# A change to a kernel

A Trainium2 kernel in raw Bass. Each change is traced through the code before it is run; then its result is given, and at the end why.

## The inputs

From the reference program:

~~~python
kernel_name = 'mk_gnn_resnorm_d1_gnn_r8_3a8f78'
_drawn_inputs = setup_inputs
def setup_inputs(seed: int=0):
    np.random.seed(seed)
    _w = jnp.asarray
    def _rec_inputs():
        import jax
        import jax.numpy as jnp
        _gk = jax.random.key(seed)
        x = -8.776e-05 + 1 * jax.random.normal(jax.random.fold_in(_gk, 1), (6250, 256), jnp.float32)
        _s = jax.random.randint(jax.random.fold_in(_gk, 2), (100000,), 0, 6250, jnp.int32)
        _d = jax.random.randint(jax.random.fold_in(_gk, 3), (100000,), 0, 6250, jnp.int32)
        _loop = jnp.arange(6250, dtype=jnp.int32)
        src = jnp.concatenate([_s, _d, _loop])
        dst = jnp.concatenate([_d, _s, _loop])
        _o = jnp.argsort(dst, stable=True)
        src = src[_o]
        dst = dst[_o]
        edge_type_16 = jax.random.randint(jax.random.fold_in(_gk, 12), (206250,), 0, 16, jnp.int32)
        edge_weight1 = jax.random.uniform(jax.random.fold_in(_gk, 13), (206250, 1), jnp.float32, 0.0, 0.999998)
        return (x, src, dst, edge_type_16, edge_weight1)
    x, src, dst, edge_type_16, edge_weight1 = _rec_inputs()
    def _L0_gnn_setup():
        import jax, jax.numpy as jnp
        import numpy as np
        N_NODES = 2500
        N_EDGES = 40000
        NUM_RELS = 16
        IN_FEAT = 256
        OUT_FEAT = 256
        key = jax.random.key(seed)
        k_h, k_w, k_n, k_s, k_d, k_r = jax.random.split(key, 6)
        h = jax.random.normal(k_h, (N_NODES, IN_FEAT), dtype=jnp.float32)
        weight = jax.random.normal(k_w, (NUM_RELS, IN_FEAT, OUT_FEAT), dtype=jnp.float32)
        norm = jax.random.uniform(k_n, (N_EDGES, 1), dtype=jnp.float32)
        src = jax.random.randint(k_s, (N_EDGES,), 0, N_NODES, dtype=jnp.int32)
        dst = jax.random.randint(k_d, (N_EDGES,), 0, N_NODES, dtype=jnp.int32)
        rel_type = jax.random.randint(k_r, (N_EDGES,), 0, NUM_RELS, dtype=jnp.int32)
        return {'h': h, 'weight': weight, 'norm': norm, 'src': src, 'dst': dst, 'rel_type': rel_type}
    _L0_gnn_all = _L0_gnn_setup()
    _L0_gnn_in = {k: v for k, v in _L0_gnn_all.items() if k in ('weight',)}
    del _L0_gnn_all
    return {'x': x, 'src': src, 'dst': dst, 'edge_type_16': edge_type_16, 'edge_weight1': edge_weight1, 'L0_gnn_weight': _L0_gnn_in['weight']}
def setup_inputs(seed=0):
    import zlib
    import numpy as np
    out = dict(_drawn_inputs(seed))
    spreads = {}
    factors = {}
    for name, (base, spread) in spreads.items():
        noise = np.random.default_rng([zlib.crc32(name.encode()), seed]).standard_normal(out[name].shape)
        drawn = base * np.exp(spread * noise) if base else spread * noise
        out[name] = jnp.asarray(drawn.astype(out[name].dtype))
    for name, factor in factors.items():
        out[name] = (out[name] * factor).astype(out[name].dtype)
    return out
~~~

## The kernel

This version passes the check below. Parts that the changes do not touch are left out, as marked.

~~~python
from collections import namedtuple
from contextlib import ExitStack
from itertools import count
from math import ceil, sqrt
import concourse.bass as bass
from concourse import mybir
ALU = mybir.AluOpType
ACT = mybir.ActivationFunctionType
AX_X = mybir.AxisListType.X
F32 = mybir.dt.float32
F32R = mybir.dt.float32r
I32 = mybir.dt.int32
P = 128
EPS = 1e-5
SB = 128
UNIT = 1
SPREAD = 3.9
def windows(nodes, edges):
    degree = edges / nodes
    sigma = sqrt(degree)
    tiles = ceil((degree * SB + SPREAD * sigma * sqrt(SB)) / P)
    spans = []
# ... lines 23 to 30 left out
    return found
def part_windows(degree, nodes, tiles):
    sigma = sqrt(degree)
    found = []
    for j in range(tiles):
        hit = [b for b in range(nodes)
               if max(0, degree * b - SPREAD * sigma * sqrt(b)) // P <= j
               <= min(tiles - 1, (degree * (b + 1) + SPREAD * sigma * sqrt(b + 1) + P - 1) // P)]
        if hit:
            found.append((hit[0], hit[-1] + 1))
    return found
Step = namedtuple("Step", "row column first end parts")
def build(nc, x, src, dst, rel, norm, weight, out):
    N, F = x.shape
    E = src.shape[0]
    R = weight.shape[0]
    KH = F // P
    NB = ceil(N / SB)
    LAST = N - (NB - 1) * SB
    WIN = windows(N, E)
    CT = len(WIN)
    CE = CT * P
    GN = 512 // R
    GROUPS = SB // GN
    OPEN = 2
    RING = 11
    WIDE_FROM, WIDE = 2, 17
    PARTS = ceil(N / GN)
    PT = 10
    BT = GROUPS * PT
    PART_EDGES = PT * P
    SHARED = 6
    DEGREE = E / N
    WMAX = max(end - first for first, end in WIN) * R
    SROW = 330
    SROWS = E // SROW
    SP = 125
    SC = SROWS // SP
    PACK = 125
    BOUNDS = PARTS - GROUPS
    HALF = BOUNDS // 2
    FIRST_AT, TOTAL_AT = 16, 212
    PAD_DST = 1 << 19
# ... lines 74 to 88 left out
    LAST_TILES = len([1 for step in plan[NB - 1] if step.row >= BT - PT and step.column < BT])
    length = [len(steps) for steps in plan] + [BT, BT]
# ... lines 91 to 93 left out
    for n, (b, step) in enumerate(flat):
        row_done[b, step.row] = n
        for part, _, _ in step.parts:
# ... lines 97 to 107 left out
    EVAC_LAG = 4
    LOWER_LAG = 9
    SLOTS = 3
    CONVERT, TURN, COPY, KEYS = range(4)
    FIRST_PREPARE = (14, 15, 16, 17)
    SECOND_PREPARE = (1, 2, 4, 6)
    PREPARE = (18, 21, 26, 31)
    AHEAD = 2
    SEEK_ROW, SEEK_GATHER, SEEK_EDGE, SEEK_TURN, SEEK_TABLE, SEEK_COUNTS, SEEK_COPY = 2, 8, 10, 9, 11, 12, 13
    WEIGHTS_AT = {12 + n * 23 // R: n for n in range(R)}
    WEIGHTS_BEFORE = 2
    SURE = 8
    CONFIRM = 3
    PRODUCT_FROM = 8
    NORM_AT = 10
    ENDED_AT, TOTAL_STEP, FLAG_AT = 12, 14, 18
    def products_at(b, t):
        if b == NB - 1:
            return 2 if PRODUCT_FROM <= t < PRODUCT_FROM + KH * R // 2 else 0
        def upto(t):
            return 0 if t < PRODUCT_FROM else ceil(KH * R * (t - PRODUCT_FROM + 1) / (length[b] - PRODUCT_FROM))
        return upto(t) - upto(t - 1)
    DIRECT = 4
    ET = 125
    NT = E // ET
    NR = 125
    NN = N // NR
    assert NT * ET == E and NN * NR == N and KH * P == F and ET <= P
    acc = nc.dram_tensor("acc", [N, F], F32, kind="Internal").ap()
    packed = nc.dram_tensor("packed", [4, E + PART_EDGES], I32, kind="Internal").ap()
    norm_i = norm.rearrange("e a -> (e a)").bitcast(I32)
    with ExitStack() as ctx:
        def sb(name, shape, dt=F32):
            return ctx.enter_context(nc.sbuf_tensor(name, shape, dt))
        fast = ExitStack()
        def sbf(name, shape, dt=F32):
            return fast.enter_context(nc.sbuf_tensor(name, shape, dt))
        def sem(name):
            return ctx.enter_context(nc.semaphore(name))
# ... lines 147 to 149 left out
        eps_col = sb("eps_col", [P, 1])
# ... lines 151 to 182 left out
        col_iota = sb("col_iota", [P, WMAX])
        rows = sb("rows", [P, BT, F])
        spread = sb("spread", [P, RING, WMAX])
        xr = sb("xr", [P, F])
        direct_idx = sb("direct_idx", [P, DIRECT], I32)
        z_rows = sb("z_rows", [P, 3, F])
        z, z_own, z_out = (z_rows[:, n, :] for n in range(3))
        z_stat = sb("z_stat", [P, 6])
        z_mv = sb("z_mv", [P, 2])
        z_std = sb("z_std", [P, 1])
        z_rstd = sb("z_rstd", [P, 1])
        flag_f = sb("flag_f", [1, 1])
        flag_i = sb("flag_i", [1, 1], I32)
        w_raw = sb("w_raw", [P, 2, KH, F])
        w_parts = sbf("w_parts", [P, R, KH, 2, F], F32R)
        a_hi = sbf("a_hi", [P, 2, KH, R, SB], F32R)
        a_lo = sbf("a_lo", [P, 2, KH, R, SB], F32R)
        fast.close()
        w_sb = sb("w_sb", [P, R, KH, F])
        g_src = sb("g_src", [P, 1], I32)
        g_dst = sb("g_dst", [P, 1], I32)
        g_rel = sb("g_rel", [P, 1], I32)
        g_norm = sb("g_norm", [P, 1])
        g_dstf = sb("g_dstf", [P, 1])
        g_relf = sb("g_relf", [P, 1])
        g_dstw = sb("g_dstw", [P, P])
# ... lines 209 to 224 left out
        ps_a = ctx.enter_context(nc.psum_tensor("ps_a", [P, OPEN, KH, GN * R], F32))
        ps_m = ctx.enter_context(nc.psum_tensor("ps_m", [P, 512], F32))
        ps_i = ctx.enter_context(nc.psum_tensor("ps_i", [P, 512], F32))
        ps_z = ctx.enter_context(nc.psum_tensor("ps_z", [P, 2, 512], F32))
# ... lines 229 to 234 left out
        fit = SC * BOUNDS // WMAX
        assert WIDE - RING <= fit + 2 * KH * F // WMAX
        def spread_at(n):
            later = slot_of[n] - RING
            if later < 0:
                return spread[:, slot_of[n], :]
            if later < fit:
                return over_below[:, later * WMAX:later * WMAX + WMAX]
            return over_w_raw[:, (later - fit) * WMAX:(later - fit) * WMAX + WMAX]
        hit_cmp = z_rows.rearrange("p n f -> p (n f)")[:, 0:2 * SROW].rearrange("p (q e) -> p q e", q=2)
        ps_f = ps_m[:, 256:512]
        iota = ps_i[:, 0:WMAX]
        ps_t = ps_m[:, 0:KH * P].rearrange("p (k e) -> p k e", k=KH)
        ps_d = ps_z[:, 1, 0:P]
        ps_r = ps_a[:, :, 0, :]
        ps_s = ps_z[:, 0, 0:F]
        general_weights_in = sem("general_weights_in")
        constants_made = sem("constants_made")
        acc_filled = sem("acc_filled")
# ... lines 254 to 288 left out
        edges_converted = sem("edges_converted")
        edges_turned = sem("edges_turned")
        edges_copied = sem("edges_copied")
        keys_made = sem("keys_made")
        spreads_made = sem("spreads_made")
        tiles_summed = sem("tiles_summed")
        a_upper_made = sem("a_upper_made")
        products_made = sem("products_made")
        own_rows_in = sem("own_rows_in")
        residual_added = sem("residual_added")
        upper_added = sem("upper_added")
        variance_steps = sem("variance_steps")
        deviation_made = sem("deviation_made")
        rows_normalised = sem("rows_normalised")
        rows_out = sem("rows_out")
        seek_steps = sem("seek_steps")
        flag_steps = sem("flag_steps")
        blocks_counted = sem("blocks_counted")
        count_ended = sem("count_ended")
# ... lines 308 to 311 left out
        columns_made = sem("columns_made")
# ... lines 313 to 315 left out
        a_lower_made = sem("a_lower_made")
# ... lines 317 to 320 left out
        G = slice(0, ET)
        def wait(eng, s, b, per, more):
            if b * per + more > 0:
                eng.wait_ge(s, b * per + more)
        def blocks(eng, one):
            for k in range(NB + 2):
                one(k, k < NB, 1 <= k <= NB, 2 <= k)
        def signals(n):
            return ends_before[n] + 1 if n >= 0 else 0
        def prepared(b, t, step):
            if b == 0:
                return [1] if t == FIRST_PREPARE[step] else []
            found = [2] if b == 1 and t == SECOND_PREPARE[step] else []
            if t == PREPARE[step] and 3 <= b + AHEAD < NB:
                found.append(b + AHEAD)
            return found
        evacuated_at = {}
        for part, n in closes.items():
            evacuated_at.setdefault(n, []).append(part)
        def columns(b):
            return CT if b == 0 else BT
        def own_tiles(b):
            return [step.row for step in plan[b] if step.column < BT]
        def pair(row):
            return row // PT * (SURE // 2) + row % PT // 2
        def is_late(b, row):
            return row % PT >= SURE or (b == 0 and row == CT - 1)
        upto, so_far = {}, {}
        for b in range(NB):
# ... lines 350 to 354 left out
        def arrives(b, row):
            return late_in[row // PT] if is_late(b, row) else rows_in[pair(row)]
        def arrival(b, row):
            if is_late(b, row):
                return late_in[row // PT], 16 if row == CT - 1 else 32
            return rows_in[pair(row)], upto[b, row]
        def fast_sync(sp):
            def load_edges(b):
                for s in range(GROUPS):
                    n = GROUPS * (b - 1) + s
                    first = sp.value_load(first_i[0:1, n:n + 1], min_val=0, max_val=E)
                    sp.dma_start(raw[PT * s:PT * s + PT, :, :],
                                 packed[:, bass.ds(first, PART_EDGES)].rearrange("a (j p) -> j a p", p=P)).then_inc(
                                     edges_in, 16)
            def raw_left(b):
                sp.wait_ge(edges_converted, b)
                sp.wait_ge(edges_turned, b)
            def load_weights(n):
                if n >= 2:
                    sp.wait_ge(w_lower_made, n - 1)
                sp.dma_start(w_raw[:, n % 2, :, :], weight[n, :, :].rearrange("(k p) n -> p k n", p=P)).then_inc(
                    weights_in[n % 2], 16)
# ... lines 377 to 380 left out
            sp.dma_start(sample_i[0:SP, :], dst.rearrange("(p c e) -> p c e", c=SC, e=SROW)[:, :, 0],
                         allow_slow_non_contiguous=True).then_inc(samples_in, 16)
            sp.dma_start(xr[:, :], x[0:SB, :]).then_inc(own_rows_in, 16)
            for n in range(WEIGHTS_BEFORE):
                load_weights(n)
# ... lines 386 to 394 left out
            load_edges(3)
            for b in range(1, NB):
                if b + 3 < NB:
                    raw_left(b + 3)
                    load_edges(b + 3)
                sp.wait_ge(rows_normalised, b)
                rows_of = min(SB, N - b * SB)
                sp.dma_start(out[(b - 1) * SB:b * SB, :], z_out[:, :]).then_inc(rows_out, 16)
                sp.dma_start(xr[0:rows_of, :], x[b * SB:b * SB + rows_of, :]).then_inc(own_rows_in, 16)
            sp.wait_ge(rows_normalised, NB)
            EVEN = LAST // 16 * 16
            sp.dma_start(out[(NB - 1) * SB:N - LAST + EVEN, :], z_out[0:EVEN, :]).then_inc(rows_out, 16)
            sp.dma_start(out[N - LAST + EVEN:N, :], z_out[EVEN:LAST, :]).then_inc(rows_out, 16)
            flag = uncounted(sp)
            sp.wait_ge(rows_out, (NB + 1) * 16)
            return flag
        def fast_pool(pool):
            pool.memset(ident[:, :], 0.0).then_inc(constants_made, 1)
            pool.iota(bound_row[:, :], [[GN, BOUNDS]], base=SB, channel_multiplier=0,
                      allow_small_or_imprecise_dtypes=True).then_inc(constants_made, 1)
            pool.iota(bound_col[:, :], [[GN * HALF, 2]], base=SB, channel_multiplier=GN,
                      allow_small_or_imprecise_dtypes=True).then_inc(constants_made, 1)
            pool.wait_ge(constants_made, 3)
            pool.affine_select(out=ident[:, :], in_=ident[:, :], compare_op=ALU.not_equal, fill=1.0,
# ... lines 419 to 430 left out
            def gather(b, row, arrived):
                index = direct_idx[:, row:row + 1] if b == 0 and row < DIRECT else idx[:, b % SLOTS, row:row + 1]
                pool.indirect_dma_start(rows[:, row, :], None, x,
                                        bass.IndirectOffsetOnAxis(ap=index, axis=0)).then_inc(arrived, 16)
            def confirm(s):
                pool.wait_ge(late_in[s], gathered[s])
                pool.sem_inc(optional_rows_in, 1)
            def buffer_left(b, row):
                used = [row_done[b - 1, r] for r in ([row, row + 1] if row % PT == SURE else [row]) if (b - 1, r) in row_done]
                if used:
                    pool.wait_ge(tiles_summed, signals(max(used)))
# ... lines 442 to 478 left out
        def fast_vector(dve):
            seek_step = count(1)
            key_step = count(1)
            def done(ins):
                ins.then_inc(seek_steps, 1)
                dve.wait_ge(seek_steps, next(seek_step))
            def seek_samples():
                dve.wait_ge(samples_in, 16)
                done(dve.tensor_copy(sample[0:SP, :], sample_i[0:SP, :]))
                for c in range(SC):
                    dve.tensor_scalar(below[0:SP, c, :], bound_row[0:SP, :], sample[0:SP, c:c + 1], None,
                                      ALU.is_gt).then_inc(samples_compared, 1)
            B = slice(0, HALF)
            def seek_row():
                dve.wait_ge(samples_counted, 1)
                done(dve.tensor_scalar(hit_row[B, :], ps_f[B, 0:2], -1.0, 0.0, ALU.add, ALU.max))
                dve.tensor_copy(hit_row_i[B, :], hit_row[B, :]).then_inc(hit_row_made, 1)
            def seek_edge():
                dve.wait_ge(hit_row_in, 32)
                for q in range(2):
                    done(dve.tensor_scalar(hit_cmp[B, q, :], hit_dst[B, q, :], bound_col[B, q:q + 1], None, ALU.is_lt))
                    done(dve.reduce_sum(hit_cnt[B, q:q + 1], hit_cmp[B, q, :], axis=AX_X))
                dve.scalar_tensor_tensor(out=first_edge[B, :], in0=hit_row[B, :], scalar=float(SROW),
                                         in1=hit_cnt[B, :], op0=ALU.mult, op1=ALU.add).then_inc(first_edge_made, 1)
            def seek_table():
                dve.wait_ge(first_edge_turned, 2)
# ... lines 505 to 507 left out
                done(dve.tensor_scalar(first_near[0:1, :], first_tile[0:1, :], float(-(1 << 23)), None, ALU.add))
                dve.tensor_scalar(first_i[0:1, :], first_near[0:1, :], float(P), None, ALU.mult).then_inc(
                    first_edges_ready, 1)
                done(dve.tensor_tensor(tiles_row[0:1, 0:BOUNDS - 1], first_near[0:1, 1:BOUNDS],
# ... lines 512 to 515 left out
            def seek_copy():
                later = sorted({step.column: step for step in plan[2]}.items())
                for column, step in later:
                    dve.memset(win_base[:, column:column + 1], float(step.first * R - 1)).then_inc(window_bases_made, 1)
                    dve.memset(win_width[:, column:column + 1], float((step.end - step.first) * R)).then_inc(
                        window_bases_made, 1)
                dve.wait_ge(window_bases_made, len(first_runs) + 3 + 2 * len(later))
                dve.wait_ge(tile_counts_spread, 1)
                dve.tensor_copy(tiles_of[:, :], ps_f[:, FIRST_AT:FIRST_AT + BOUNDS]).then_inc(tile_counts_copied, 1)
            def key_done(ins):
                ins.then_inc(key_steps, 1)
                dve.wait_ge(key_steps, next(key_step))
            def count_keys(upto, width, k):
                key_done(dve.tensor_tensor(key_in[:, 0:upto], key[:, k, 0:upto], width[:, :], ALU.is_le))
                key_done(dve.scalar_tensor_tensor(out=key_hit[:, 0:upto], in0=key[:, k, 0:upto], scalar=1.0,
                                                  in1=key_in[:, 0:upto], op0=ALU.is_ge, op1=ALU.mult))
                key_done(dve.reduce_sum(hits[:, :], key_hit[:, 0:upto], axis=AX_X))
                dve.tensor_tensor(total[:, :], total[:, :], hits[:, :], ALU.add).then_inc(blocks_counted, 1)
            def first_keys():
                dve.wait_ge(edges_copied, 1)
                m = meta[:, 0, :, 0:CT]
                dve.tensor_copy(idx[:, 0, 0:CT], m[:, 0, :]).then_inc(keys_made, 1)
                key_done(dve.scalar_tensor_tensor(out=key_a[:, 0:CT], in0=m[:, 1, :], scalar=float(R), in1=m[:, 2, :],
                                                  op0=ALU.mult, op1=ALU.add))
                key_done(dve.scalar_tensor_tensor(out=key[:, 0, 0:CT], in0=key_a[:, 0:CT], scalar=block_base[:, 0:1],
                                                  in1=first_base[:, :], op0=ALU.subtract, op1=ALU.subtract))
                count_keys(CT, first_width, 0)
            def keys(b):
                k = b % SLOTS
                dve.wait_ge(edges_copied, b + 1)
                m = meta[:, k, :, :]
                dve.tensor_copy(idx[:, k, :], m[:, 0, :]).then_inc(keys_made, 1)
# ... lines 548 to 564 left out
                count_keys(BT + GROUPS, win_width, k)
            def normalise(b):
                wait(dve, products_made, b, 1, -1)
                wait(dve, own_rows_in, b, 16, -16)
                dve.tensor_tensor(z_own[:, :], xr[:, :], ps_z[:, b % 2, 0:F], ALU.add).then_inc(upper_added, 1)
                wait(dve, upper_added, b, 1, -1)
                dve.tensor_tensor(z[:, :], z_own[:, :], ps_z[:, b % 2, F:2 * F], ALU.add).then_inc(residual_added, 1)
                wait(dve, residual_added, b, 1, -1)
                dve.bn_stats(z_stat[:, :], z[:, :]).then_inc(variance_steps, 1)
                wait(dve, variance_steps, b, 2, -3)
                dve.bn_aggr(z_mv[:, :], z_stat[:, :]).then_inc(variance_steps, 1)
                wait(dve, deviation_made, b, 1, -1)
                dve.reciprocal(z_rstd[:, :], z_std[:, :]).then_inc(rstd_made, 1)
                wait(dve, rstd_made, b, 1, -1)
                wait(dve, rows_out, b, 16, -32)
                dve.tensor_scalar(z_out[:, :], z[:, :], z_mv[:, 0:1], z_rstd[:, :],
                                  ALU.subtract, ALU.mult).then_inc(rows_normalised, 1)
            def lower_part(part):
                b, g = part // GROUPS, part % GROUPS
                for h in range(KH):
                    dve.wait_ge(a_upper_made, KH * part + h + 1)
                    nodes = min(GN, N - GN * part)
                    at_g = slice(g * GN, g * GN + nodes)
                    dve.tensor_tensor(a_lo[:, b % 2, h, :, at_g],
                                      ps_a[:, g % OPEN, h, 0:nodes * R].rearrange("p (n r) -> p r n", r=R),
                                      a_hi[:, b % 2, h, :, at_g].bitcast(F32), ALU.subtract).then_inc(
                                          a_lower_made, 1)
            def tile_block(b, sums, products, rows_):
                for t in range(length[b]):
                    n = start_of[b] + t
                    if b == NB - 2 and t == ENDED_AT:
                        dve.wait_ge(blocks_counted, NB)
                        dve.sem_inc(count_ended, 1)
                    if b == NB - 2 and t == FLAG_AT:
                        dve.wait_ge(flag_steps, 1)
                        dve.tensor_scalar(flag_f[:, :], ps_f[0:1, TOTAL_AT:TOTAL_AT + 1], float(E), None,
                                          ALU.not_equal).then_inc(flag_steps, 1)
                        dve.wait_ge(flag_steps, 2)
                        dve.tensor_copy(flag_i[:, :], flag_f[:, :]).then_inc(flag_steps, 1)
                    if sums:
                        if b == 0 and t in WEIGHTS_AT:
                            w = WEIGHTS_AT[t]
                            dve.wait_ge(w_upper_made, w + 1)
                            dve.tensor_tensor(w_parts[:, w, :, 1, :], w_raw[:, w % 2, :, :],
                                              w_parts[:, w, :, 0, :].bitcast(F32), ALU.subtract).then_inc(w_lower_made, 1)
                        for ahead in prepared(b, t, KEYS):
                            keys(ahead)
                        if b == 0 and t in seek:
                            seek[t]()
                        step = plan[b][t]
                        width = (step.end - step.first) * R
                        if last_user[n] >= 0:
                            dve.wait_ge(tiles_summed, signals(last_user[n]))
                        dve.tensor_scalar(spread_at(n)[:, 0:width], iota[:, 0:width],
                                          key[:, b % SLOTS, step.column:step.column + 1],
                                          meta[:, b % SLOTS, 3, step.row:step.row + 1],
                                          ALU.is_equal, ALU.mult).then_inc(spreads_made, 1)
                    for part in evacuated_at.get(n - LOWER_LAG, ()):
                        lower_part(part)
                    if rows_ and t == NORM_AT:
                        normalise(b)
            first_runs = runs([step.first * R for step in plan[0]])
            for base, t0, t1 in first_runs:
                dve.memset(first_base[:, t0:t1], float(base - 1)).then_inc(window_bases_made, 1)
            dve.memset(spare[:, 2 * SROW + BOUNDS:], 0.0).then_inc(window_bases_made, 1)
            dve.memset(total[:, :], 0.0).then_inc(window_bases_made, 1)
            dve.memset(ones_row[:, :], 1.0).then_inc(window_bases_made, 1)
            dve.memset(ones[:, :], 1.0).then_inc(columns_made, 1)
            dve.memset(eps_col[:, :], EPS).then_inc(columns_made, 1)
            dve.wait_ge(window_bases_made, len(first_runs) + 3)
            dve.wait_ge(window_widths_made, len(runs([step.end - step.first for step in plan[0]])))
            dve.wait_ge(constants_made, 6)
            dve.tensor_copy(iota, col_iota[:, :]).then_inc(columns_made, 1)
            first_keys()
            dve.wait_ge(columns_made, 3)
            seek_samples()
            seek = {SEEK_ROW: seek_row, SEEK_EDGE: seek_edge, SEEK_TABLE: seek_table, SEEK_COPY: seek_copy}
            blocks(dve, tile_block)
        def runs(values):
            starts = [n for n, v in enumerate(values) if n == 0 or v != values[n - 1]]
            return [(values[n], n, m) for n, m in zip(starts, starts[1:] + [len(values)])]
        def fast_scalar(act):
            def convert_edges(b):
                wait(act, edges_in, b, 64, 64)
                wait(act, edges_turned, b, 1, 0)
                C = columns(b)
                act.activation(raw_f[0:C, :, :], raw[0:C, 0:3, :], ACT.Copy).then_inc(edges_converted, 1)
            def copy_edges(b):
                k, C = b % SLOTS, columns(b)
                wait(act, edges_turned, b, 1, 1)
                if b >= SLOTS:
                    act.wait_ge(spreads_made, start_of[b - SLOTS + 1])
                act.activation(meta[:, k, :, 0:C], ps_m[:, 0:4 * C].rearrange("p (a t) -> p a t", a=4),
                               ACT.Copy).then_inc(edges_copied, 1)
            def pack_edges():
                for a, v in enumerate((src, dst, rel, norm_i)):
                    act.dma_start(packed[a, 0:E].rearrange("(p e) -> p e", p=PACK),
                                  v.rearrange("(p e) -> p e", p=PACK)).then_inc(edges_packed, 16)
                act.wait_ge(padding_made, 2)
                for a in range(4):
                    act.dma_start(packed[a, E:E + PART_EDGES].rearrange("(p e) -> p e", p=64),
                                  pad_i[:, int(a == 1), :]).then_inc(edges_packed, 16)
            def evacuate(part):
                b, g = part // GROUPS, part % GROUPS
                act.wait_ge(tiles_summed, signals(closes[part]))
                if g == 0:
                    wait(act, products_made, b, 1, -1)
                nodes = min(GN, N - GN * part)
                for h in range(KH):
                    act.activation(a_hi[:, b % 2, h, :, g * GN:g * GN + nodes],
                                   ps_a[:, g % OPEN, h, 0:nodes * R].rearrange("p (n r) -> p r n", r=R),
                                   ACT.Copy).then_inc(a_upper_made, 1)
            def tile_block(b, sums, products, rows_):
                for t in range(length[b]):
                    if sums:
                        if b == 0 and t in WEIGHTS_AT:
                            n = WEIGHTS_AT[t]
                            act.wait_ge(weights_in[n % 2], 16 * (n // 2 + 1))
                            act.activation(w_parts[:, n, :, 0, :], w_raw[:, n % 2, :, :], ACT.Copy).then_inc(
                                w_upper_made, 1)
                        for ahead in prepared(b, t, CONVERT):
                            convert_edges(ahead)
                        for ahead in prepared(b, t, COPY):
                            copy_edges(ahead)
                    for part in evacuated_at.get(start_of[b] + t - EVAC_LAG, ()):
                        evacuate(part)
                    if rows_ and t == NORM_AT:
                        if b == 2:
                            act.wait_ge(columns_made, 2)
                        wait(act, variance_steps, b, 2, -2)
                        act.activation(z_std[:, :], z_mv[:, 1:2], ACT.Sqrt, bias=eps_col[:, :]).then_inc(
                            deviation_made, 1)
            convert_edges(0)
            copy_edges(0)
            pack_edges()
            blocks(act, tile_block)
        def fast_tensor(pe):
            def seek_count():
                pe.wait_ge(columns_made, 2)
                pe.wait_ge(edges_copied, 1)
                pe.wait_ge(samples_compared, SC)
                for q in range(2):
                    for c in range(SC):
                        ins = pe.matmul(ps_f[0:HALF, q:q + 1], below[0:SP, c, q * HALF:(q + 1) * HALF],
                                        ones[0:SP, :], start=c == 0, stop=c == SC - 1)
                ins.then_inc(samples_counted, 1)
            def seek_turn():
                pe.wait_ge(first_edge_made, 1)
                for q in range(2):
                    at_q = FIRST_AT + q * HALF
                    pe.transpose(ps_f[0:1, at_q:at_q + HALF], first_edge[0:HALF, q:q + 1],
                                 ident[0:HALF, 0:HALF]).then_inc(first_edge_turned, 1)
            def seek_counts():
                pe.wait_ge(tile_counts_made, 1)
                pe.matmul(ps_f[:, FIRST_AT:FIRST_AT + BOUNDS], ones_row[0:1, :], tiles_row[0:1, :],
                          start=True, stop=True).then_inc(tile_counts_spread, 1)
            def turn_edges(b):
                wait(pe, edges_converted, b, 1, 1)
                wait(pe, edges_copied, b, 1, 0)
                if b == 1:
                    pe.wait_ge(tile_counts_copied, 1)
                C = columns(b)
                for a in range(4):
                    v = raw_f[0:C, a, :] if a < 3 else raw[0:C, a, :].bitcast(F32)
                    ins = pe.transpose(ps_m[:, a * C:(a + 1) * C], v, ident[0:C, 0:C])
                ins.then_inc(edges_turned, 1)
            def product(b, n):
                r, h = n // KH, n % KH
                if n == 0:
                    if b == 1:
                        pe.wait_ge(w_lower_made, R)
                    wait(pe, a_lower_made, b, GROUPS * KH, 0)
                    wait(pe, residual_added, b, 1, -2)
                zk, ak = ps_z[:, (b + 1) % 2, :], (b + 1) % 2
                pe.matmul(zk, a_hi[:, ak, h, r, :], w_parts[:, r, h, :, :].rearrange("p a f -> p (a f)"),
                          start=n == 0, stop=False, skip_group_check=True)
                ins = pe.matmul(zk[:, 0:F], a_lo[:, ak, h, r, :], w_parts[:, r, h, 0, :],
                                start=False, stop=n == KH * R - 1, skip_group_check=True)
                if n == KH * R - 1:
                    ins.then_inc(products_made, 1)
            def tile_block(b, sums, products, rows_):
                done, arrived = 0, set()
                for t in range(length[b]):
                    if sums:
                        n, step = start_of[b] + t, plan[b][t]
                        if b == NB - 2 and t == TOTAL_STEP:
                            pe.wait_ge(count_ended, 1)
                            pe.matmul(ps_f[0:1, TOTAL_AT:TOTAL_AT + 1], total[:, :], ones[:, :], start=True,
                                      stop=True).then_inc(flag_steps, 1)
                        for ahead in prepared(b, t, TURN):
                            turn_edges(ahead)
                        if b == 0 and t == SEEK_TURN:
                            seek_turn()
                        if b == 0 and t == SEEK_COUNTS:
                            seek_counts()
                        pe.wait_ge(spreads_made, n + 1)
                        if step.row not in arrived:
                            arrived.add(step.row)
                            if b == 0 or step.row % PT < SURE:
                                if arrival(b, step.row) not in arrived:
                                    arrived.add(arrival(b, step.row))
                                    pe.wait_ge(*arrival(b, step.row))
                            elif step.row % PT == SURE:
                                pe.wait_ge(optional_rows_in, GROUPS * (b - 1) + step.row // PT + 1)
                        for h in range(KH):
                            for part, begin, stop in step.parts:
                                if opens[part] == n and part >= OPEN:
                                    pe.wait_ge(a_lower_made, KH * (part - OPEN) + h + 1)
                            for part, begin, stop in step.parts:
                                g, zero = part % GROUPS, (part % GROUPS) * GN
                                if begin < 0:
                                    zero -= SB
                                ins = pe.matmul(
                                    ps_a[:, g % OPEN, h, (begin - zero) * R:(stop - zero) * R],
                                    rows[:, step.row, h * P:(h + 1) * P],
                                    spread_at(n)[:, (begin - step.first) * R:(stop - step.first) * R],
                                    start=opens[part] == n, stop=False, skip_group_check=True)
                        if n in ends:
                            ins.then_inc(tiles_summed, 1)
                    if products:
                        for _ in range(products_at(b, t)):
                            product(b, done)
                            done += 1
            pe.wait_ge(constants_made, 4)
            turn_edges(0)
            seek_count()
            blocks(pe, tile_block)
        def uncounted(eng):
            eng.wait_ge(flag_steps, 3)
            return eng.value_load(flag_i[0:1, 0:1], min_val=0, max_val=1)
        def general_sync(sp):
            sp.dma_start(acc, x).then_inc(acc_filled, 16)
            sp.dma_start(w_sb[:, :, :, :], weight.rearrange("r (k p) n -> p r k n", p=P)).then_inc(
# ... lines 798 to 840 left out
        def general_vector(dve):
            dve.wait_ge(constants_made, 9)
            with dve.Fori(0, NT) as i:
                c = i * 11
                def done(ins):
                    ins.then_inc(general_steps, 1)
                dve.wait_ge(tile_edges_in, i * 64 + 64)
                done(dve.tensor_copy(g_dstf[G, :], g_dst[G, :]))
# ... lines 849 to 865 left out
                for r in range(R):
                    dve.wait_ge(relation_multiplied, i * R + r + 1)
                    if r == 0:
                        dve.tensor_scalar(g_y[G, :], ps_r[G, r % 2, 0:F], g_mask[G, r:r + 1], None,
                                          ALU.mult).then_inc(relation_added, 1)
                    else:
                        dve.wait_ge(relation_added, i * R + r)
                        dve.scalar_tensor_tensor(out=g_y[G, :], in0=ps_r[G, r % 2, 0:F], scalar=g_mask[G, r:r + 1],
                                                 in1=g_y[G, :], op0=ALU.mult, op1=ALU.add).then_inc(relation_added, 1)
                dve.wait_ge(sums_made, i + 1)
                dve.wait_ge(dst_rows_in, i * 16 + 16)
# ... lines 877 to 879 left out
            L = slice(0, NR)
            with dve.Fori(0, NN) as t:
                dve.wait_ge(norm_rows_in, t * 16 + 16)
                c = NT * 11 + t * 4
                dve.bn_stats(n_stat[L, :], g_rows[L, :]).then_inc(general_steps, 1)
                dve.wait_ge(general_steps, c + 1)
                dve.sem_inc(ticks, 1)
                dve.bn_aggr(n_mv[L, :], n_stat[L, :]).then_inc(general_steps, 1)
                dve.wait_ge(general_steps, c + 2)
                dve.sem_inc(norm_variance_made, 1)
                dve.wait_ge(norm_deviation_made, t + 1)
                dve.reciprocal(n_rstd[L, :], n_std[L, :]).then_inc(general_steps, 1)
                dve.wait_ge(general_steps, c + 3)
                dve.tensor_scalar(n_out[L, :], g_rows[L, :], n_mv[L, 0:1], n_rstd[L, :],
                                  ALU.subtract, ALU.mult).then_inc(general_steps, 1)
                dve.wait_ge(general_steps, c + 4)
                dve.sem_inc(norm_rows_made, 1)
        def general_scalar(act):
            with act.Fori(0, NT) as i:
                act.wait_ge(messages_turned, i * 3 + 2)
                act.activation(g_msgT[:, :, 0:ET], ps_t[:, :, 0:ET], ACT.Copy).then_inc(messages_copied, 1)
            with act.Fori(0, NN) as t:
                act.wait_ge(norm_variance_made, t + 1)
                act.activation(n_std[0:NR, :], n_mv[0:NR, 1:2], ACT.Sqrt, bias=eps_col[0:NR, :]).then_inc(
                    norm_deviation_made, 1)
        def general_tensor(pe):
            pe.wait_ge(general_weights_in, 16)
            with pe.Fori(0, NT) as i:
# ... lines 908 to 913 left out
                for r in range(R):
                    if r >= 2:
                        pe.wait_ge(relation_added, i * R + r - 1)
                    for k in range(KH):
                        ins = pe.matmul(ps_r[G, r % 2, 0:F], g_msgT[:, k, 0:ET], w_sb[:, r, k, :],
                                        start=k == 0, stop=k == KH - 1)
                    ins.then_inc(relation_multiplied, 1)
                pe.wait_ge(relation_added, i * R + R)
                pe.matmul(ps_s[G, :], g_eq[G, 0:ET], g_y[G, :], start=True, stop=True).then_inc(sums_made, 1)
        @block.sync
        def _(sp):
            flag = fast_sync(sp)
            with sp.If(flag == 1):
                general_sync(sp)
        @block.gpsimd
        def _(pool):
            fast_pool(pool)
            with pool.If(uncounted(pool) == 1):
                general_pool(pool)
        @block.vector
        def _(dve):
            fast_vector(dve)
            with dve.If(uncounted(dve) == 1):
                general_vector(dve)
        @block.scalar
        def _(act):
            fast_scalar(act)
            with act.If(uncounted(act) == 1):
                general_scalar(act)
        @block.tensor
        def _(pe):
            fast_tensor(pe)
            with pe.If(uncounted(pe) == 1):
                general_tensor(pe)
_INS = ["x", "src", "dst", "edge_type_16", "edge_weight1", "L0_gnn_weight"]
def kernel(**inputs):
# ... lines 950 to 954 left out
    for name in _INS:
        a = np.ascontiguousarray(inputs[name])
        arrays[f"in_{name}"] = a
        args.append(nc.dram_tensor(f"in_{name}", a.shape, mybir.dt.from_np(a.dtype), kind="ExternalInput").ap())
    out = nc.dram_tensor("out", inputs["x"].shape, F32, kind="ExternalOutput").ap()
# ... lines 960 to 962 left out
~~~

## The check

Each version is built for the chip and then run in the instruction-level simulator with its race detector on. The run must end, and the outputs must be finite and agree with the reference within bounds. A version can fail by a data race, a semaphore race, a deadlock, NaN or inf, wrong values, a read of memory that it has not written, or a refusal by the build. The simulator fills memory that was never written with NaN and refuses most reads of bytes that still belong to an earlier tile.

## Change 1, to the kernel above

~~~diff
--- before.py
+++ after.py
@@ -121,6 +121,9 @@
     PRODUCT_FROM = 8
     NORM_AT = 10
     ENDED_AT, TOTAL_STEP, FLAG_AT = 12, 14, 18
+    HALF_ROWS = (64, LAST - 64)
+    HALF_FROM, HALF_EACH, LAST_NORM_AT = 27, 3, 28
+    assert 64 == 2 * GN and NB % 2 and length[NB - 1] > HALF_FROM + KH * R // HALF_EACH
     def products_at(b, t):
         if b == NB - 1:
             return 2 if PRODUCT_FROM <= t < PRODUCT_FROM + KH * R // 2 else 0
@@ -195,8 +198,8 @@
         flag_i = sb("flag_i", [1, 1], I32)
         w_raw = sb("w_raw", [P, 2, KH, F])
         w_parts = sbf("w_parts", [P, R, KH, 2, F], F32R)
-        a_hi = sbf("a_hi", [P, 2, KH, R, SB], F32R)
-        a_lo = sbf("a_lo", [P, 2, KH, R, SB], F32R)
+        a_both = sbf("a_both", [P, 2, 2, KH, R, SB], F32R)
+        a_hi, a_lo = a_both[:, 0], a_both[:, 1]
         fast.close()
         w_sb = sb("w_sb", [P, R, KH, F])
         g_src = sb("g_src", [P, 1], I32)
@@ -241,6 +244,12 @@
             if later < fit:
                 return over_below[:, later * WMAX:later * WMAX + WMAX]
             return over_w_raw[:, (later - fit) * WMAX:(later - fit) * WMAX + WMAX]
+        half_sum = (ps_z[:, (NB - 1) % 2, :], ps_m[:, :])
+        half_own = (xr, col_iota[:, 0:F])
+        half_low = (spread[:, 0, 0:F], spread[:, 1, 0:F])
+        half_one = (z_rows[:, 1, :], spread[:, 2, 0:F])
+        half_two = (z_rows[:, 0, :], spread[:, 3, 0:F])
+        half_out = (z_rows[:, 2, :], spread[:, 4, 0:F])
         hit_cmp = z_rows.rearrange("p n f -> p (n f)")[:, 0:2 * SROW].rearrange("p (q e) -> p q e", q=2)
         ps_f = ps_m[:, 256:512]
         iota = ps_i[:, 0:WMAX]
@@ -295,6 +304,12 @@
         a_upper_made = sem("a_upper_made")
         products_made = sem("products_made")
         own_rows_in = sem("own_rows_in")
+        late_own_rows_in = sem("late_own_rows_in")
+        half_products_made = sem("half_products_made")
+        half_lower_moved = sem("half_lower_moved")
+        half_steps = sem("half_steps")
+        half_deviation_made = sem("half_deviation_made")
+        half_normalised = sem("half_normalised")
         residual_added = sem("residual_added")
         upper_added = sem("upper_added")
         variance_steps = sem("variance_steps")
@@ -401,12 +416,17 @@
                 rows_of = min(SB, N - b * SB)
                 sp.dma_start(out[(b - 1) * SB:b * SB, :], z_out[:, :]).then_inc(rows_out, 16)
                 sp.dma_start(xr[0:rows_of, :], x[b * SB:b * SB + rows_of, :]).then_inc(own_rows_in, 16)
-            sp.wait_ge(rows_normalised, NB)
-            EVEN = LAST // 16 * 16
-            sp.dma_start(out[(NB - 1) * SB:N - LAST + EVEN, :], z_out[0:EVEN, :]).then_inc(rows_out, 16)
-            sp.dma_start(out[N - LAST + EVEN:N, :], z_out[EVEN:LAST, :]).then_inc(rows_out, 16)
+            sp.wait_ge(columns_made, 3)
+            late = N - HALF_ROWS[1]
+            sp.dma_start(half_own[1][0:HALF_ROWS[1], :], x[late:N, :]).then_inc(late_own_rows_in, 16)
+            sp.wait_ge(half_normalised, 1)
+            sp.dma_start(out[late - HALF_ROWS[0]:late, :], half_out[0][0:HALF_ROWS[0], :]).then_inc(rows_out, 16)
+            sp.wait_ge(half_normalised, 2)
+            EVEN = HALF_ROWS[1] // 16 * 16
+            sp.dma_start(out[late:late + EVEN, :], half_out[1][0:EVEN, :]).then_inc(rows_out, 16)
+            sp.dma_start(out[late + EVEN:N, :], half_out[1][EVEN:HALF_ROWS[1], :]).then_inc(rows_out, 16)
             flag = uncounted(sp)
-            sp.wait_ge(rows_out, (NB + 1) * 16)
+            sp.wait_ge(rows_out, (NB + 2) * 16)
             return flag
         def fast_pool(pool):
             pool.memset(ident[:, :], 0.0).then_inc(constants_made, 1)
@@ -579,6 +599,27 @@
                 wait(dve, rows_out, b, 16, -32)
                 dve.tensor_scalar(z_out[:, :], z[:, :], z_mv[:, 0:1], z_rstd[:, :],
                                   ALU.subtract, ALU.mult).then_inc(rows_normalised, 1)
+            def normalise_half(n):
+                S, sums, step = slice(0, HALF_ROWS[n]), half_sum[n], count(6 * n + 1)
+                def step_done(ins):
+                    ins.then_inc(half_steps, 1)
+                    dve.wait_ge(half_steps, next(step))
+                dve.wait_ge(half_products_made, n + 1)
+                dve.wait_ge(half_lower_moved, n + 1)
+                if n == 0:
+                    dve.wait_ge(own_rows_in, NB * 16)
+                    dve.wait_ge(rows_out, (NB - 1) * 16)
+                else:
+                    dve.wait_ge(late_own_rows_in, 16)
+                step_done(dve.tensor_tensor(half_one[n][S, :], half_own[n][S, :], sums[S, 0:F], ALU.add))
+                step_done(dve.tensor_tensor(half_two[n][S, :], half_one[n][S, :], sums[S, F:2 * F], ALU.add))
+                step_done(dve.tensor_tensor(half_one[n][S, :], half_two[n][S, :], half_low[n][S, :], ALU.add))
+                step_done(dve.bn_stats(z_stat[S, :], half_one[n][S, :]))
+                step_done(dve.bn_aggr(z_mv[S, :], z_stat[S, :]))
+                dve.wait_ge(half_deviation_made, n + 1)
+                step_done(dve.reciprocal(z_rstd[S, :], z_std[S, :]))
+                dve.tensor_scalar(half_out[n][S, :], half_one[n][S, :], z_mv[S, 0:1], z_rstd[S, :],
+                                  ALU.subtract, ALU.mult).then_inc(half_normalised, 1)
             def lower_part(part):
                 b, g = part // GROUPS, part % GROUPS
                 for h in range(KH):
@@ -621,8 +662,10 @@
                                           ALU.is_equal, ALU.mult).then_inc(spreads_made, 1)
                     for part in evacuated_at.get(n - LOWER_LAG, ()):
                         lower_part(part)
-                    if rows_ and t == NORM_AT:
+                    if rows_ and t == NORM_AT and b < NB:
                         normalise(b)
+                    if b == NB - 1 and t == LAST_NORM_AT:
+                        normalise(NB)
             first_runs = runs([step.first * R for step in plan[0]])
             for base, t0, t1 in first_runs:
                 dve.memset(first_base[:, t0:t1], float(base - 1)).then_inc(window_bases_made, 1)
@@ -640,6 +683,8 @@
             seek_samples()
             seek = {SEEK_ROW: seek_row, SEEK_EDGE: seek_edge, SEEK_TABLE: seek_table, SEEK_COPY: seek_copy}
             blocks(dve, tile_block)
+            for n in range(2):
+                normalise_half(n)
         def runs(values):
             starts = [n for n, v in enumerate(values) if n == 0 or v != values[n - 1]]
             return [(values[n], n, m) for n, m in zip(starts, starts[1:] + [len(values)])]
@@ -674,6 +719,18 @@
                     act.activation(a_hi[:, b % 2, h, :, g * GN:g * GN + nodes],
                                    ps_a[:, g % OPEN, h, 0:nodes * R].rearrange("p (n r) -> p r n", r=R),
                                    ACT.Copy).then_inc(a_upper_made, 1)
+            def deviation(b):
+                wait(act, variance_steps, b, 2, -2)
+                act.activation(z_std[:, :], z_mv[:, 1:2], ACT.Sqrt, bias=eps_col[:, :]).then_inc(deviation_made, 1)
+            def half_lower(n):
+                act.wait_ge(half_products_made, n + 1)
+                act.activation(half_low[n][0:HALF_ROWS[n], :], half_sum[n][64:64 + HALF_ROWS[n], 0:F],
+                               ACT.Copy).then_inc(half_lower_moved, 1)
+            def half_deviation(n):
+                act.wait_ge(half_steps, 6 * n + 5)
+                S = slice(0, HALF_ROWS[n])
+                act.activation(z_std[S, :], z_mv[S, 1:2], ACT.Sqrt, bias=eps_col[S, :]).then_inc(
+                    half_deviation_made, 1)
             def tile_block(b, sums, products, rows_):
                 for t in range(length[b]):
                     if sums:
@@ -688,16 +745,19 @@
                             copy_edges(ahead)
                     for part in evacuated_at.get(start_of[b] + t - EVAC_LAG, ()):
                         evacuate(part)
-                    if rows_ and t == NORM_AT:
+                    if rows_ and t == NORM_AT and b < NB:
                         if b == 2:
                             act.wait_ge(columns_made, 2)
-                        wait(act, variance_steps, b, 2, -2)
-                        act.activation(z_std[:, :], z_mv[:, 1:2], ACT.Sqrt, bias=eps_col[:, :]).then_inc(
-                            deviation_made, 1)
+                        deviation(b)
+                    if b == NB - 1 and t == LAST_NORM_AT:
+                        deviation(NB)
             convert_edges(0)
             copy_edges(0)
             pack_edges()
             blocks(act, tile_block)
+            for n in range(2):
+                half_lower(n)
+                half_deviation(n)
         def fast_tensor(pe):
             def seek_count():
                 pe.wait_ge(columns_made, 2)
@@ -742,6 +802,20 @@
                                 start=False, stop=n == KH * R - 1, skip_group_check=True)
                 if n == KH * R - 1:
                     ins.then_inc(products_made, 1)
+            def half_product(g, n):
+                r, h = n // KH, n % KH
+                if n == 0:
+                    pe.wait_ge(a_lower_made, (PARTS - GROUPS + 2 * g + 2) * KH)
+                    if g == 0:
+                        pe.wait_ge(residual_added, NB - 2)
+                    else:
+                        pe.wait_ge(flag_steps, 2)
+                        pe.wait_ge(edges_copied, NB)
+                ins = pe.matmul(half_sum[g], a_both[:, :, (NB - 1) % 2, h, r, 64 * g:64 * g + 64],
+                                w_parts[:, r, h, :, :].rearrange("p a f -> p (a f)"),
+                                start=n == 0, stop=n == KH * R - 1)
+                if n == KH * R - 1:
+                    ins.then_inc(half_products_made, 1)
             def tile_block(b, sums, products, rows_):
                 done, arrived = 0, set()
                 for t in range(length[b]):
@@ -781,10 +855,17 @@
                                     start=opens[part] == n, stop=False, skip_group_check=True)
                         if n in ends:
                             ins.then_inc(tiles_summed, 1)
-                    if products:
+                    if products and b < NB:
                         for _ in range(products_at(b, t)):
                             product(b, done)
                             done += 1
+                    if b == NB - 1 and t >= HALF_FROM:
+                        for n in range(HALF_EACH * (t - HALF_FROM), HALF_EACH * (t - HALF_FROM + 1)):
+                            if n < KH * R:
+                                half_product(0, n)
+                    if b == NB and t == 0:
+                        for n in range(KH * R):
+                            half_product(1, n)
             pe.wait_ge(constants_made, 4)
             turn_edges(0)
             seek_count()
~~~

### Trace

1. Inventory in diff order.
   - Constants: `HALF_ROWS`, `HALF_FROM, HALF_EACH, LAST_NORM_AT = 27, 3, 28`, and an assert on `length[NB - 1]`.
   - `a_hi` and `a_lo` become views of one `a_both`.
   - Views over `ps_z`, `ps_m`, `xr`, `col_iota`, `spread` slots 0-4 and `z_rows`.
   - Six semaphores.
   - Sync: a late load into `col_iota`, three final stores, and a new final `rows_out` count.
   - Vector: `normalise_half`; `normalise(NB)` moved to block NB-1, step 28; calls after `blocks`.
   - Scalar: `deviation`, `half_lower`, `half_deviation`.
   - Tensor: `half_product`, part 0 in block NB-1 and part 1 in block NB.

2. Numbers. N=6250, NB=49, LAST=106, R=16, KH=2, GN=32, PARTS=196. `HALF_ROWS` is (64, 42). Part 195 has 10 nodes. Does the assert hold? It needs length[48] > 27+10 = 37. The plan lines are left out. Ten nodes give about 330+71 edges, plus up to 127 of offset, so five tiles. That makes 30+5 own tiles, plus three or four shared steps, or 38 to 39. This estimate satisfies the assert.

3. Views. Is 256 within WMAX? For the first block's tiles near node 110 the spread is about 7 nodes on each side plus 4, so 18 to 20 nodes, or 288 to 320 columns. The existing assert `WIDE - RING <= fit + ...` fits 320. `0:F` stays inside `col_iota` and each spread slot. `a_both` holds exactly the bytes of the two old tensors, so there is no growth.

4. The new stationary operand is `a_both[:, :, (NB - 1) % 2, h, r, 64 * g:64 * g + 64]`, shape [128, 2, 64], so 128 columns: 64 of hi, then 64 of lo. The outer step is 2·2·16·128 = 8192 elements, which fits 16 bits. The moving operand is 512 wide (w_hi, w_lo), and the output [128, 512] is one 2 KiB bank. Rows 0-63 get hi·w_hi and hi·w_lo. Rows 64-127 get lo·w_hi in columns 0:F, and lo·w_lo there is never read. The old three products are all present. A 3-D stationary operand is new here; nothing printed rejects it.

5. Is anything read unwritten in half 1? Columns 106-127 of buffer 0 hold block 46's values, already written. They feed rows 42-63 and 106-127, while reads stop at 42 and at 64+42=106. Closed.

6. Waits of half 0: `a_lower_made >= (192+0+2)*2 = 388`, so parts 0..193 are lowered, which covers columns 0-63. `residual_added >= 47`: calls for b=2..48 make 47, and the 47th has read `ps_z[:, 0]`, the bank half 0 overwrites. Products of block 47 use `ps_z[:, 1]`, as does `normalise(49)` (49 % 2 = 1). No bank is shared.

7. Can the PE wait at t=27 deadlock? Part 193 closes near step 22-23 in row order. Scalar evacuates it at about t=27, before its step-28 `deviation(NB)`. Vector lowers it at about t=32. To get there Vector passes t=28, where `normalise(NB)` needs products_made 48 (PE finishes at t=23, 2 per step from 8), own_rows_in 48·16 and rows_out 47·16, both triggered by rows_normalised 47, and deviation_made 48. None needs PE beyond 27. The ring of 17 puts Vector's slot for t=32 at user 15, which is done. Even a ring of 11 gives 21. Part 193's close is at or before 27 by this order, though the plan builder is unseen. No cycle appears.

8. Half 0 finishes with n=30,31 at t=37, below 38. Half 1 runs at b=49, t=0, after `a_lower_made >= 392`. Vector reaches that in block 49, whose loop still has 40 steps. Its other waits are `flag_steps >= 2` (Vector has read the total from `ps_f`) and `edges_copied >= 49` (Scalar has copied every block out of `ps_m`). Earlier Vector reads of `ps_f` precede the flag read on a strict FIFO queue. The overwrite of the whole `ps_m` bank is covered.

9. Could `half_lower(0)` write `spread[:, 0]` while the last steps still read it? half_products_made 1 alone does not cover step 38, which may follow. Scalar, however, reaches `half_lower` only after all its evacuations, including part 195 with `act.wait_ge(tiles_summed, signals(closes[part]))`. Part 195's last own tile is the last row, and the Trainium skill's TensorE page has matmuls completing in program order. All spread readers are then done, and their writers before them via spreads_made. Closed.

10. Do two engines read one bank together? `half_lower` reads `half_sum[n]`, and Vector waits `half_lower_moved >= n+1` before touching it. While Scalar reads `ps_m` for half 1, Vector can at most be on `ps_z`. The PSUM page's collision rule is respected. Input partitions 64:128 or 64:106 going to output partition 0 start on quadrant boundaries.

11. Vector chain. `half_steps` runs 1..6 and then 7..12, and Scalar waits for 5 and 11, the `bn_aggr` completions. `reciprocal` waits half_deviation_made n+1. Each read after write has its own wait, the final one by steps 6 and 12. Half 1's `z_std` overwrite follows step 11, after reciprocal step 6. Could half 1 overwrite `z_mv` under half 0's final `tensor_scalar`? The latter is ahead on the strict FIFO, with four waited instructions completing between them.

12. Half 0 buffers. `half_out[0]` is the old `z_out`; `rows_out >= 48*16` waits for all 48 full stores. Those also imply rows_normalised 48, so `z`, `z_own` and `z_mv` are free. `own_rows_in >= 49*16` covers `xr[0:106]`, loaded after the last old read.

13. `col_iota` is reused. `columns_made >= 3` says Vector's copy into `iota` is done, and rows_normalised 48 comes later still. `late_own_rows_in` guards Vector's read. Other uses in left-out general code do not run when the flag is 0.

14. Stores: late=6208; rows 6144:6208 from 0:64, 6208:6240 from 0:32, 6240:6250 from 32:42. Everything is covered once. Count: 48+1+2 = 51 = NB+2. The old `rows_normalised >= NB` wait is gone and the total is now 48; the loop's last wait is 48. `deviation` waits 2·49-2 = 96 against 48·2 steps.

15. Groups without `skip_group_check`: `half_sum` starts at n=0 and stops at n=31, over identical full-bank regions, with no other group in that bank. Earlier `ps_z` products bypassed the check, and their readers are finished. Is `a_both` read alongside part 194's writes? The columns are disjoint (0:64 against 64:96).

16. Weighing. No fault follows from the printed lines. The residual risks are the builder's acceptance of the 3-D stationary operand and the unseen plan behind the assert and part 193's close. The riskiest new access is Scalar's write to `spread[:, 0]`, closed by the `tiles_summed` wait in `evacuate(195)`. The forecast is a pass.

Verdict before the run: it passes the check (chance of passing: 82 in 100).

### Result

The version was refused by the build.

~~~text
AssertionError: matmul: the stationary operand (lhsT) lowers to [[16384, 128], [8192, 2], [1, 64]], which must be a [K, M] pattern with exactly one free dimension (got 3 dims including the partition dim); slice or rearrange lhsT so its free dims merge (the compiler back end: "RHS AP can only have one free dimension")
  line 872, in fast_tensor: blocks(pe, tile_block)
  line 342, in blocks: one(k, k < NB, 1 <= k <= NB, 2 <= k)
  line 865, in tile_block: half_product(0, n)
  line 814, in half_product: ins = pe.matmul(half_sum[g], a_both[:, :, (NB - 1) % 2, h, r, 64 * g:64 * g + 64],
~~~

## Trying a fix

The build refuses the stationary operand of `half_product(0, n)`. In `[[16384, 128], [8192, 2], [1, 64]]` the first pair is the partitions; 8192 = 2·KH·R·SB = 2·2·16·128 steps from hi to lo, and 64 columns follow. As 64 steps of 1 do not reach 8192, the free dims cannot merge, whichever `g`. Change 1's `a_both[:, :, ...]` slice set this off. Step 4 computed this step but judged only its size. A repair can store hi and lo of one half as 128 adjacent columns, while `product` keeps 128-column runs of `a_hi` and `a_lo` for every other block. Only block NB-1 feeds `half_product`, so its evacuation can place half `g` in plane `g` of `a_both`, hi in 0:64 and lo in 64:128. No other printed matmul takes a two-run stationary operand.

~~~diff
--- before.py
+++ after.py
@@ -251,4 +251,8 @@
         half_two = (z_rows[:, 0, :], spread[:, 3, 0:F])
         half_out = (z_rows[:, 2, :], spread[:, 4, 0:F])
+        def a_part(low, part, h, nodes):
+            b, g = part // GROUPS, part % GROUPS
+            plane, at = (g // 2, 64 * low + g % 2 * GN) if b == NB - 1 else (low, g * GN)
+            return a_both[:, plane, b % 2, h, :, at:at + nodes]
         hit_cmp = z_rows.rearrange("p n f -> p (n f)")[:, 0:2 * SROW].rearrange("p (q e) -> p q e", q=2)
         ps_f = ps_m[:, 256:512]
@@ -626,8 +630,7 @@
                     dve.wait_ge(a_upper_made, KH * part + h + 1)
                     nodes = min(GN, N - GN * part)
-                    at_g = slice(g * GN, g * GN + nodes)
-                    dve.tensor_tensor(a_lo[:, b % 2, h, :, at_g],
+                    dve.tensor_tensor(a_part(1, part, h, nodes),
                                       ps_a[:, g % OPEN, h, 0:nodes * R].rearrange("p (n r) -> p r n", r=R),
-                                      a_hi[:, b % 2, h, :, at_g].bitcast(F32), ALU.subtract).then_inc(
+                                      a_part(0, part, h, nodes).bitcast(F32), ALU.subtract).then_inc(
                                           a_lower_made, 1)
             def tile_block(b, sums, products, rows_):
@@ -717,5 +720,5 @@
                 nodes = min(GN, N - GN * part)
                 for h in range(KH):
-                    act.activation(a_hi[:, b % 2, h, :, g * GN:g * GN + nodes],
+                    act.activation(a_part(0, part, h, nodes),
                                    ps_a[:, g % OPEN, h, 0:nodes * R].rearrange("p (n r) -> p r n", r=R),
                                    ACT.Copy).then_inc(a_upper_made, 1)
@@ -812,5 +815,5 @@
                         pe.wait_ge(flag_steps, 2)
                         pe.wait_ge(edges_copied, NB)
-                ins = pe.matmul(half_sum[g], a_both[:, :, (NB - 1) % 2, h, r, 64 * g:64 * g + 64],
+                ins = pe.matmul(half_sum[g], a_both[:, g, (NB - 1) % 2, h, r, :],
                                 w_parts[:, r, h, :, :].rearrange("p a f -> p (a f)"),
                                 start=n == 0, stop=n == KH * R - 1)
~~~

Each stationary operand is now one run of 128 columns, and output rows 0-63 and 64-127 keep their meaning. Block 48 mixes hi and lo within slot 0 of both planes, but `evacuate` waits for `products_made` 47 first, which ends block 46's last use of those bytes. Parts 192-193 and 194-195 use different planes. Stale columns 42-63 and 106-127 were written by block 46. The matmul group check and the left-out plan remain as risks; a pass is likely. Chance of passing: 80 in 100.

The patched version passed the check.

The run confirms that the build accepts the operand and that the outputs agree; the patched version was not run on a chip. The patch cures the fault: hi and lo of a half really lie side by side. It changes no printed wait and keeps the split of the last block. `evacuate` and `lower_part` were tested only together with `half_product`. The printed matmuls show no further place to mend.

## Why change 1 failed

The rule that decides comes from the message, which also quotes the compiler back end: the stationary operand of a matmul has one free dimension once adjacent dimensions have merged. In the kernel before the change, `a_hi[:, ak, h, r, :]` and `a_lo[:, ak, h, r, :]` fixed every index but the partition and the last, so each was a single run.

On a chip. The build refuses this version, so no program exists and nothing reaches a chip.

The trace in hindsight. Step 4 went wrong. It called the operand "[128, 2, 64]" and closed with "A 3-D stationary operand is new here; nothing printed rejects it". Legality was assumed from the absence of a rule, and the size of the step was tested only against the 16-bit field. Step 16 named the operand's acceptance as a residual risk, yet ranked the write to `spread[:, 0]` as the riskiest access.

The printed code gave the warning. The earlier stationary operands printed in the fast path, such as `rows[:, step.row, h * P:(h + 1) * P]` and `below[0:SP, c, q * HALF:(q + 1) * HALF]`, have a single free dimension. The moving operand is explicitly merged with `rearrange("p a f -> p (a f)")`, which works because its dimensions are adjacent; those of the sliced `a_both` are not.

The semaphore counts recount correctly: 388, 47, 48·16 and 51. The patched version leaves these waits as they were, and it passed. Step 9 stated as fact that part 195's last own tile is the last row, which the printed lines do not establish.

To carry over. When a change hands `matmul` a stationary slice that keeps two or more free dimensions, write its lowered [step, count] list and check that they merge into one (each outer step equals the next inner step times its count). Here 8192 against 64 does not.
